# A change to a kernel

A Trainium2 kernel in raw Bass. Each change is traced through the code before it is run; then its result is given, and at the end why.

## The inputs

From the reference program:

~~~python
kernel_name = 'mk_xattn_ffn_d4_seqx_r8_a664a6'
~~~

The reference program's inputs, by name, type and shape:

~~~text
x: float32 [8, 128, 128]
ctx_1024: float32 [8, 128, 128]
mask_Bx1xSxS2_bk0: bool [8, 1, 128, 128]
L0_xattn_Wq: float32 [128, 128]
L0_xattn_Wk: float32 [128, 128]
L0_xattn_Wv: float32 [128, 128]
L0_xattn_Wo: float32 [128, 128]
L0_ffn_Ws: float32 [128, 8]
L0_ffn_bs: float32 [8]
L0_ffn_W1: float32 [8, 128, 512]
L0_ffn_b1: float32 [8, 512]
L0_ffn_W2: float32 [8, 512, 128]
L0_ffn_b2: float32 [8, 128]
L1_xattn_W_q: float32 [128, 128]
L1_xattn_W_k: float32 [128, 128]
L1_xattn_W_v: float32 [128, 128]
L1_xattn_W_proj: float32 [128, 128]
L1_xattn_b_proj: float32 [128]
L1_ffn_w_gate: float32 [384, 128]
L1_ffn_w_up: float32 [384, 128]
L1_ffn_w_down: float32 [128, 384]
L2_xattn_Wq: float32 [128, 128]
L2_xattn_bq: float32 [128]
L2_xattn_Wkv: float32 [128, 256]
L2_xattn_bkv: float32 [256]
L2_xattn_Wo: float32 [128, 128]
L2_xattn_bo: float32 [128]
L2_ffn_centroids: float32 [8, 128]
L2_ffn_ln_g: float32 [8, 128]
L2_ffn_ln_b: float32 [8, 128]
L2_ffn_W1: float32 [8, 128, 512]
L2_ffn_b1: float32 [8, 512]
L2_ffn_W2: float32 [8, 512, 128]
L2_ffn_b2: float32 [8, 128]
L3_xattn_Wq: float32 [16, 128, 8]
L3_xattn_bq: float32 [16, 8]
L3_xattn_Wk: float32 [16, 128, 8]
L3_xattn_bk: float32 [16, 8]
L3_xattn_Wv: float32 [16, 128, 8]
L3_xattn_bv: float32 [16, 8]
L3_xattn_Wo: float32 [128, 128]
L3_xattn_bo: float32 [128]
L3_ffn_routers: float32 [4, 128, 16]
L3_ffn_W1: float32 [16, 128, 512]
L3_ffn_W2: float32 [16, 512, 128]
~~~

## The kernel

This version passes the check below. Parts that the changes do not touch are left out, as marked.

~~~python
import concourse.bass as bass
from concourse import mybir
from contextlib import ExitStack
F32 = mybir.dt.float32
BF16 = mybir.dt.bfloat16
I32 = mybir.dt.int32
U32 = mybir.dt.uint32
U8 = mybir.dt.uint8
ALU = mybir.AluOpType
ACT = mybir.ActivationFunctionType
AX = mybir.AxisListType
P = 128
B = 8
D = 128
# ... lines 15 to 65 left out
        self.before, self.par = before, par
# ... lines 67 to 80 left out
def build(nc, a, out):
    ctx = ExitStack()
    with ctx:
# ... lines 84 to 86 left out
        def S(name):
            if name not in sems:
                sems[name] = ctx.enter_context(nc.semaphore(name))
            return sems[name]
# ... lines 91 to 102 left out
        oT = sb("oT", [P, P])
# ... lines 104 to 125 left out
        wo = sb("wo", [P, 4, D])
# ... lines 127 to 171 left out
        before = sb("before", [P, E16 + 1])
# ... lines 173 to 195 left out
        tok = sb("tok", [P, NG], I32)
        wslot = sb("wslot", [P, NG])
        xs = sb("xs", [P, 2, D])
        xsT = sb("xsT", [P, 2, P])
        hb = sb("hb", [P, F])
        oU = hb
        hs = sb("hs", [P, F])
        hT = sb("hT", [P, F])
        ys = sb("ys", [P, 2, D])
        kv = sb("kv", [P, len(BITS)], I32)
        kvm = sb("kvm", [P, WHOLE])
        lowf = sb("lowf", [P, 2])
        tbits = sb("tbits", [P, 4], I32)
        low, base, delta, cand = (tbits[:, n:n + 1] for n in range(4))
        cnt = sb("cnt", [P, 1])
        enough = sb("enough", [P, 1], BF16)
        idx = sb("idx", [P, E8], I32)
        idxf = sb("idxf", [P, E8])
        rv = sb("rv", [P, E8])
        xn2 = scr[:, 2048:3072].rearrange("p (b d) -> p b d", b=B)
        toki = scr[:, 0:B * P].bitcast(I32)
        tokf = scr[:, 1024:1024 + B * P]
        oh = scr[:, 2048:4096].rearrange("p (a t) -> p a t", a=2)
        b1z = hT[:, 0:FC * E8 * (2 * E8 - 1)].rearrange("p (c e z) -> p c e z", c=FC, e=E8)
        lnz = hs[:, 0:E8 * (2 * E8 - 1)].rearrange("p (e z) -> p e z", e=E8)
        b1rows = hb[0:E8, :]
        KTf = KT[:, :, :, :].rearrange("p c b k -> p (c b k)")
        W1d = [KTf[:, 0:2 * F], KTf[:, 2 * F:4 * F], scr[:, 7296:7296 + 2 * F],
               b2r[:, :, :].rearrange("p e d -> p (e d)")]
        W1x = [KTf[:, 0:2 * F], KTf[:, 2 * F:4 * F], x[:, :, :].rearrange("p b d -> p (b d)"),
               b2r[:, :, :].rearrange("p e d -> p (e d)")]
        W2d = [b1r[:, 2 * n:2 * n + 2, :].rearrange("p u f -> p (u f)") for n in range(4)]
        xsg = scr[:, 0:1024].rearrange("p (a d) -> p a d", a=XG)
        ysg = scr[:, 1024:1024 + NG * D].rearrange("p (a d) -> p a d", a=NG)
        yt = scr[:, 3072:4096].rearrange("p (b d) -> p b d", b=B)
        lane1 = scr[:, 4096:4608].bitcast(BF16).rearrange("p (s b) -> p s b", b=B)
        hsg = scr[:, 4608:5632].rearrange("p (a f) -> p a f", a=2)
        hTg = scr[:, 5632:6656].rearrange("p (a f) -> p a f", a=2)
        group1 = scr[:, 6656:6656 + B * NG // 2].bitcast(BF16).rearrange("p (b g) -> p b g", b=B)
        tokg = scr[:, 6720:6720 + B * NG].bitcast(BF16).rearrange("p (b n g) -> p b n g", b=B, n=2)
        rows = scr[:, 0:NG * RW].rearrange("p (g c) -> p g c", g=NG)
        lanen = scr[:, 3120:3888].bitcast(BF16).rearrange("p (s b) -> p s b", b=NG)
        groupn = scr[:, 3888:3960].bitcast(BF16).rearrange("p (b g) -> p b g", b=NG)
        fromg = scr[:, 3960:4104].bitcast(BF16).rearrange("p (b n g) -> p b n g", b=NG, n=2)
        wg = scr[:, 4104:4320].bitcast(BF16).rearrange("p (b g n) -> p b g n", b=NG, n=3)
        offs = sb("offs", [P, 2, NG])
        zrow = sb("zrow", [P, 2, 2 * NG], BF16)
        padrow = sb("padrow", [P, RW])
        ids = sb("ids", [P, B, RW - 2 * D])
        padded = sb("padded", [P, NG])
        xn_d = nc.dram_tensor("xn_d", (B * P + P, D), F32, kind="Internal").ap()
        ya_d = nc.dram_tensor("ya_d", (B * P + NG * P, D), F32, kind="Internal").ap()
        yb_d = nc.dram_tensor("yb_d", (B * P + NG * P, D), F32, kind="Internal").ap()
        xr_d = nc.dram_tensor("xr_d", (B * P + P, RW), F32, kind="Internal").ap()
        y0_d = nc.dram_tensor("y0_d", (NG * P + P, RW), F32, kind="Internal").ap()
        y1_d = nc.dram_tensor("y1_d", (NG * P + P, RW), F32, kind="Internal").ap()
        rows_from = [xr_d, y0_d, y1_d, y0_d]
        rows_to = [y0_d, y1_d, y0_d]
        wqT = sb("wqT", [P, 3, QF])
        wqTf = wqT[:, :, :].rearrange("p n k -> p (n k)")
        ranked = wqTf[:, 0:NG * E16]
        ohT = wqTf[0:E8, 0:B * P]
        erevn = wqTf[:, NG * E16:2 * NG * E16].rearrange("p (b e) -> p b e", b=NG)
        wsc = sb("wsc", [P, 36])
        wrc = sb("wrc", [P, 36])
        am = sb("am", [P, 7])
        qs = sb("qs", [P, 4, 2])
        qo = sb("qo", [P, 3, 2])
        QG, QU, QV = (scr[:, QC * B * P * n:QC * B * P * (n + 1)].rearrange("p (c t) -> p c t", c=QC) for n in range(3))
        QGi, QUi, QVi = (t.bitcast(I32) for t in (QG, QU, QV))
        PAIRS = [slice(2 * c, 2 * c + 2) for c in range(QC)]
        GU = [(0, 0, 0), (1, 2, 0), (2, 4, 0), (0, 1, 1), (1, 3, 1), (2, 5, 1)]
        magic, unmagic = wrc[:, 0:1], wrc[:, 1:2]
        psum = ctx.enter_context(nc.psum_tensor("psum", [P, 8, 512], F32))
        bank = [psum[:, n, :] for n in range(8)]
        ROUTERS = {0: rw[:, 0, :], 2: rw[:, 1, :], 3: rw16[:, 0, :]}
        Mpf = Mp[:, :, :].rearrange("p h r -> p (h r)")
        def turned(i):
            return bank[2 if i == B - 1 else 7]
        def outs(i):
# ... lines 276 to 281 stand in the diff
        OB = {1: 0, 2: 1, 3: 2}
        WU = 4
        def pair(u):
            return psum[:, u:u + 2, :].rearrange("p a n -> p (a n)")
        PAD = [("wq", 0, 0), ("wk", 0, 1), ("wq", 2, 2), ("wk", 2, 3), ("wq", 3, 4), ("wk", 3, 5)]
        def pool_rstd(pool, link, n, i):
            t = slice(PARTS[n][i].start, PARTS[n][i].stop)
            pool.wait_ge(S("var_ready"), part(n, i))
            if n == XL[1]:
                link(pool, pool.tensor_tensor(rstd[:, t], mv[:, t, 1], eps1[:, t], ALU.add))
            else:
                link(pool, pool.tensor_scalar(rstd[:, t], mv[:, t, 1], EPS, None, ALU.add))
            pool.tensor_tensor(rstd[:, t], rstd[:, t], half[:, t], ALU.pow).then_inc(S("rstd_ready"), 1)
        def pool_two_norms(pool, link, n, i):
            t = slice(PARTS[n][i].start, PARTS[n][i].stop)
            pool.wait_ge(S("var_ready"), part(n, i))
            pool.tensor_scalar(rstd[:, t], mv[:, t, 1], EPS, None, ALU.add)
            link(pool, pool.tensor_scalar(s2[:, t], mv[:, t, 1], 1.0 + EPS, EPS * EPS, ALU.mult, ALU.add))
            pool.tensor_tensor(rstds[:, :, t], rstds[:, :, t],
                               half[:, t].unsqueeze(1).to_broadcast([P, 2, t.stop - t.start]), ALU.pow
                               ).then_inc(S("rstd_ready"), 1)
            pool.wait_ge(S("rstd_ready"), part(n, i))
            pool_shift(pool, link, s2, t)
        def pool_shift(pool, link, by, t):
            link(pool, pool.tensor_tensor(m2[:, t], mv[:, t, 0], by[:, t], ALU.mult))
            pool.tensor_scalar(m2[:, t], m2[:, t], -1.0, None, ALU.mult).then_inc(S("norm2_ready"), 1)
        def pool_attention(pool, L, tiles):
            n0 = B * L
            for i in tiles:
                if i == KB and L in OB:
                    pool.wait_ge(S("ld_bo"), 16 * 5)
                    pool.tensor_tensor(x[:, :, :], x[:, :, :], bo[:, OB[L], :].unsqueeze(1).to_broadcast([P, B, D]), ALU.add
                                       ).then_inc(S("x_biased"), 1)
                for c in range(2):
                    pool.wait_ge(S("k_copied"), 4 * L + 2 * (i // 4) + c + 1)
                    if i >= KB:
                        pool.wait_ge(S("weights_ps1"), n0 + i - KB + 1)
                    pool.tensor_tensor(Km[:, i % KB, c, :, :], KT[:, c, i, :].unsqueeze(1).to_broadcast([P, 2, P]),
                                       hmask2[:, :].unsqueeze(2).to_broadcast([P, 2, P]), ALU.mult
                                       ).then_inc(S(f"km_ready{c}"), 1)
        def act_xT(act, L, k):
            t = XT_PARTS[k]
            act.wait_ge(S("xT_ps"), 5 * CHOICE[L] + k + 2)
            act.activation(xnT[:, P * t.start:P * t.stop], bank[XT_BANK[k]][:, 0:P * len(t)], ACT.Copy
                           ).then_inc(S("xT_copied"), 1)
        def act_attention(act, L):
            n0 = B * L
            def copy_queries(which):
                for n in which:
                    h, c = n // 2, n % 2
                    act.wait_ge(S("q_ps"), 4 * L + n + 1)
                    act.activation(QT[:, c, 4 * h:4 * h + 4, :].rearrange("p b k -> p (b k)"), bank[4 + n],
                                   ACT.Identity, bias=bcol[:, L, c:c + 1]).then_inc(S("q_copied"), 1)
            def exp(i, c):
                act.wait_ge(S(f"weights_ps{c}"), n0 + i + 1)
                if i > 1:
                    act.wait_ge(S(f"av_ps{c}"), n0 + i - 1)
                act.activation(PT[i % 2][:, c, :], pair(WU), ACT.Exp, scale=SCALE
                               ).then_inc(S(f"exp{c}"), 1)
            def copy_oU(i):
                act.wait_ge(S("av_ps1"), n0 + i + 1)
                if i > 0:
                    act.wait_ge(S("avs_ps"), n0 + i)
                act.activation(oU[:, :], bank[6], ACT.Copy).then_inc(S("oU_copied"), 1)
            def copy_oT(i):
                act.wait_ge(S("oT_ps"), n0 + i + 1)
                act.activation(oT[:, :], outs(i)[:, 0:P], ACT.Copy).then_inc(S("oT_copied"), 1)
            if L != 2:
                act_keys(act, L, 4)
            for n in range(2):
                act.wait_ge(S("xnT_ps"), 2 * XT[L] + n + 1)
                act.activation(xnT[:, 512 * n:512 * n + 512], bank[6 * n], ACT.Copy).then_inc(S("xnT_copied"), 1)
                if n == 0 or L == 0:
                    copy_queries(range(2 * n, 2 * n + 2))
            for i in range(B + 2):
                if i < B:
                    exp(i, 0)
                if i == 0 and L > 0:
                    copy_queries(range(2, 4))
                if 0 < i <= B:
                    copy_oU(i - 1)
                if i > 1:
                    copy_oT(i - 2)
                if i >= B and L in CHOICE:
                    for k in range(2 * (i - B), 2 * (i - B) + 2):
                        act_xT(act, L, k)
                if i < B:
                    exp(i, 1)
        def tile_stats(dve, tiles, src):
            for b in tiles:
                last = dve.bn_stats(stats[:, b, :], src[:, b, :])
            return last
        def part_variance(dve, link, n, i, last):
            link(dve, last)
            for b in PARTS[n][i]:
                last = dve.bn_aggr(mv[:, b, :], stats[:, b, :])
            last.then_inc(S("var_ready"), 1)
        def normalise_tiles(dve, n, i, src, dst, tiles):
            dve.wait_ge(S("rstd_ready"), part(n, i))
            for b in tiles:
                dve.tensor_scalar(dst[:, b, :], src[:, b, :], mv[:, b, 0:1], rstd[:, b:b + 1],
                                  ALU.subtract, ALU.mult).then_inc(S("xn_ready"), 1)
        def sum_and_normalise(dve, link, n, add):
            for i, tiles in enumerate(HALVES):
                add(i)
                part_variance(dve, link, n, i, tile_stats(dve, tiles, x))
            for i, tiles in enumerate(HALVES):
                normalise_tiles(dve, n, i, x, xn, tiles)
        def dve_values(dve, L):
            if L > 0:
                dve.wait_ge(S("ld_bo"), 16 * 5)
            for n in range(2):
                dve.wait_ge(S("v_ps"), 2 * L + n + 1)
                src = bank[2 + n].rearrange("p (b h d) -> p b h d", b=4, h=H)
                dst = Va[:, 4 * n:4 * n + 4, :, 0:DH]
                if L in VB:
                    for b in range(4):
                        last = dve.tensor_tensor(dst[:, b], src[:, b],
                                                 bv[:, VB[L], :].rearrange("p (h d) -> p h d", h=H), ALU.add)
                else:
                    last = dve.tensor_copy(dst, src)
            last.then_inc(S("v_copied"), 1)
        def dve_attention(dve, link, L):
            n0 = B * L
            def shifted_queries(i):
                dve.wait_ge(S("max_ps"), n0 + i + 1)
                if i > 0:
                    dve.wait_ge(S("weights_ps1"), n0 + i)
                dve.tensor_tensor(Qa[:, :, :], max_bank(i)[:, 0:256].rearrange("p (c q) -> p c q", c=2), QT[:, :, i, :],
                                  ALU.add).then_inc(S("qa_ready"), 1)
            def normalise(i):
                dve.wait_ge(S("avs_ps"), n0 + i + 1)
                avs = turned(i).rearrange("p (h n) -> p h n", h=H)
                link(dve, dve.reciprocal(rs[:, :].unsqueeze(2), avs[:, :, DH:DH + 1]))
                dve.tensor_tensor(o_sb[:, :].rearrange("p (h d) -> p h d", h=H), avs[:, :, 0:DH],
                                  rs[:, :].unsqueeze(2).to_broadcast([P, H, DH]), ALU.mult
                                  ).then_inc(S("o_ready"), 1)
            def zeros(i, c):
                dve.wait_ge(S(f"scores{c}"), n0 + i + 1)
                dve.tensor_scalar(ind[:, i % 2, c, :], pair(2 * c), 0.0, FILL, ALU.is_equal, ALU.mult
                                  ).then_inc(S(f"zeros{c}"), 1)
            def maxima(i, c):
                dve.wait_ge(S(f"masked{c}" if L == 0 else f"scores{c}"), n0 + i + 1)
                dve.tensor_reduce(Mpe[:, :, :, :, c, DH],
                                  pair(2 * c).rearrange("p (r b j k) -> p r b j k", r=2, b=2, j=2), AX.X, ALU.max, negate=True
                                  ).then_inc(S(f"max{c}"), 1)
            def residual(i):
                dve.wait_ge(S("proj_ps"), n0 + i + 1)
# ... lines 430 to 436 stand in the diff
                dve.scalar_tensor_tensor(rwc[:, CHOICE[L], 0:E], bank[4][:, 256:256 + E], -1.0 / D, ROUTERS[L],
                                         ALU.mult, ALU.add).then_inc(S("router_centred"), 1)
            n = XL[L] + 1
            if L < 3:
                dve_values(dve, L)
            if L == 0:
                zeros(0, 0)
                zeros(0, 1)
            maxima(0, 0)
            maxima(0, 1)
            shifted_queries(0)
            if L == 0:
                zeros(1, 0)
                zeros(1, 1)
            else:
                maxima(1, 0)
            for i in range(B + 2):
                if i + 1 < B and L == 0:
                    maxima(i + 1, 0)
                if i + 1 < B:
                    maxima(i + 1, 1)
                if i >= B:
                    dve.wait_ge(S("x_res"), n0 + i - 2)
                    last = tile_stats(dve, [i - 3], x)
                if i == B:
                    part_variance(dve, link, n, 0, last)
                    if L in CHOICE:
                        centre_router()
                    normalise(B - 1)
                if i == B + 1:
                    normalise_tiles(dve, n, 0, x, xn, range(0, EARLY if L in CHOICE else 6))
# ... lines 468 to 477 stand in the diff
                    else:
                        maxima(i + 2, 0)
                if 0 < i < B:
                    normalise(i - 1)
                if i + 2 < B and L == 0:
                    zeros(i + 2, 1)
            dve.wait_ge(S("x_res"), n0 + B)
            part_variance(dve, link, n, 1, tile_stats(dve, [B - 1], x))
            if L not in CHOICE:
                normalise_tiles(dve, n, 1, x, xn, PARTS[n][1])
        def normalise_rest(dve, L):
            n = XL[L] + 1
            if L < 3:
                normalise_tiles(dve, n, 0, x, xn, range(EARLY, 6))
            normalise_tiles(dve, n, 1, x, xn, PARTS[n][1])
        def unread(pe, b, n):
            for _ in range(n):
                pe.matmul(bank[b], identb[:, :], spareb, start=True, stop=True)
        def unread_beside(pe, n):
            for _ in range(n):
                pe.matmul(bank[6][:, 256:512], identb[:, :], spareb[:, 0:256], start=False, stop=True, skip_group_check=True)
        def pe_xnT(pe, ready, n):
            for b in range(B):
                if b == ENDED[0].stop:
                    unread(pe, 5, 5)
                pe.wait_ge(S(ready), n + b + 1)
                ins = pe.transpose(bank[b // 4][:, P * (b % 4):P * (b % 4) + P], xn[:, b, :], ident[:, :])
                if b % 4 == 3:
                    ins.then_inc(S("xnT_ps"), 1)
        def pe_values(pe, L):
            for b in range(B):
                ins = pe.matmul(bank[2 + b // 4][:, P * (b % 4):P * (b % 4) + P], ctxT[:, P * b:P * b + P],
                                wv[:, L, :], start=True, stop=True)
                if b % 4 == 3:
                    ins.then_inc(S("v_ps"), 1)
        def pe_keys_ahead(pe, L):
            for n in range(4):
                h, c = n // 2, n % 2
                pe.matmul(bank[2 + n], wk[:, L, HC * c:HC * c + HC, :].rearrange("p h r -> p (h r)"),
                          ctxT[:, 512 * h:512 * h + 512], start=True, stop=True).then_inc(S("k_ps"), 1)
        def act_keys(act, L, first):
            for n in range(4):
                h, c = n // 2, n % 2
                act.wait_ge(S("k_ps"), 4 * L + n + 1)
                act.activation(KT[:, c, 4 * h:4 * h + 4, :].rearrange("p b k -> p (b k)"), bank[first + n],
                               ACT.Identity, bias=bcol[:, 4 + L, c:c + 1]).then_inc(S("k_copied"), 1)
        def pe_attention(pe, L):
            n0 = B * L
            if L == 1:
                pe.wait_ge(S("ld_wv"), 96)
                pe.wait_ge(S("fill_ready"), 1)
                pe.wait_ge(S("w_pad"), len(PAD))
                pe.wait_ge(S("late_copied"), 1)
            if L == 2:
                pe.wait_ge(S("b1_copied"), 2)
            if L == 3:
                pe.wait_ge(S("y_ready"), M0.nb + M1.nb)
                pe.wait_ge(S("hT_copied"), M0.nb + M1.nb)
            def project(w, src, n):
                h, c = n // 2, n % 2
                return pe.matmul(bank[4 + n], w[:, L, HC * c:HC * c + HC, :].rearrange("p h r -> p (h r)"),
                                 src[:, 512 * h:512 * h + 512], start=True, stop=True)
            def phase(p):
                i, e = p // 2, p % 2
                j, d = (p - 3) // 2, (p - 3) % 2
                scoring, weighing = i < B, 0 <= j < B
                if scoring and i > 0:
                    pe.wait_ge(S(f"max{e}"), n0 + i)
                if weighing and d == 0:
                    pe.wait_ge(S("qa_ready"), n0 + j + 1)
                    if j > 0:
                        pe.wait_ge(S("exp1"), n0 + j)
                if weighing and d == 1:
                    pe.wait_ge(S("exp0"), n0 + j + 1)
                for c in range(2):
                    if scoring:
                        if i == 0:
                            pe.wait_ge(S("q_copied"), 4 * L + c + 1)
                        pe.wait_ge(S(f"km_ready{c}"), n0 + i + 1)
                        for r in range(2):
                            rows = slice(32 * (2 * r + e), 32 * (2 * r + e) + 32)
                            ins = pe.matmul(bank[2 * e + r][:, 2 * P * c:2 * P * c + 2 * P], QT[rows, c, i, :],
                                            Km[rows, i % KB, c, :, :].rearrange("p v k -> p (v k)"),
                                            start=c == 0, stop=L > 1, skip_group_check=True)
                        if c == 1 and L != 1:
                            ins.then_inc(S(f"scores{e}"), 1)
                    if weighing:
                        for v in range(2):
                            for r in range(2):
                                rows = slice(32 * (2 * r + d), 32 * (2 * r + d) + 32)
                                k = P * (2 * c + v)
                                ins = pe.matmul(bank[WU + r][:, k:k + P], Km[rows, j % KB, c, v, :], Qa[rows, c, :],
                                                start=c == 0 and v == 0, stop=L > 1, skip_group_check=True)
                        if c == 1 and L > 1:
                            ins.then_inc(S(f"weights_ps{d}"), 1)
                if weighing and L == 1:
                    for r in range(2):
                        ins = pe.matmul(bank[WU + r].rearrange("p (j q) -> p j q", j=4), fill[:, j, :],
                                        identb[:, :].unsqueeze(1).to_broadcast([P, 4, P]),
                                        start=False, stop=True, skip_group_check=True)
                    ins.then_inc(S(f"weights_ps{d}"), 1)
                if scoring and L == 1:
                    for r in range(2):
                        ins = pe.matmul(bank[2 * e + r].rearrange("p (j k) -> p j k", j=4), identb[:, :],
                                        fill[:, i, :].unsqueeze(1).to_broadcast([P, 4, P]),
                                        start=False, stop=True, skip_group_check=True)
                    ins.then_inc(S(f"scores{e}"), 1)
            def mask_weights(j, d):
                for r in range(2):
                    for v in range(HV):
                        k = P * (HV * r + v)
                        ins = pe.matmul(bank[WU + r][:, P * v:P * v + P], ind[:, j % 2, d, k:k + P], identb[:, :],
                                        start=False, stop=True, skip_group_check=True)
                ins.then_inc(S(f"weights_ps{d}"), 1)
            def mask_zeros(i, c):
                pe.wait_ge(S(f"zeros{c}"), i + 1)
                for r in range(2):
                    ins = pe.matmul(bank[2 * c + r], identb[:, :], ind[:, i % 2, c, 512 * r:512 * r + 512],
                                    start=False, stop=True, skip_group_check=True)
                ins.then_inc(S(f"masked{c}"), 1)
            def turn_maxima(i):
                for c in range(2):
                    pe.wait_ge(S(f"max{c}"), n0 + i + 1)
                if i > 1:
                    pe.wait_ge(S("oU_copied"), n0 + i - 1)
                for c in range(2):
                    ins = pe.transpose(max_bank(i)[:, P * c:P * c + P], Mpf[:, P * c:P * c + P], ident[:, :])
                ins.then_inc(S("max_ps"), 1)
            def attend(i, c):
# ... lines 607 to 612 stand in the diff
                    p, g = 32 * (2 * r + v), 2 * c + b
                    ins = pe.matmul(bank[6][p:p + DH + 1, P * g:P * g + P], Va[:, i, h, :],
                                    PT[i % 2][:, c, P * j:P * j + P], start=True, stop=True)
# ... lines 616 to 622 stand in the diff
                ins.then_inc(S("avs_ps"), 1)
            def out_transpose(i):
                pe.wait_ge(S("o_ready"), n0 + i + 1)
# ... lines 626 to 632 stand in the diff
                    pe.wait_ge(S("xn_ready"), XR[L] + b + 1)
                    ins = pe.transpose(bank[6 * n][:, P * (b % 4):P * (b % 4) + P], xn[:, b, :], ident[:, :])
                ins.then_inc(S("xnT_ps"), 1)
            def queries(n):
                pe.wait_ge(S("xnT_copied"), 2 * XT[L] + n // 2 + 1)
                pe.wait_ge(S("k_copied"), 4 * L + n + 1)
                project(wq, xnT, n).then_inc(S("q_ps"), 1)
            if L == 2:
                unread(pe, 5, 12)
            else:
                for n in range(2):
                    project(wk, ctxT, n).then_inc(S("k_ps"), 1)
                pe_values(pe, L)
                if L == 1:
                    pe.wait_ge(S("x_combined"), 2)
                for n in range(2, 4):
                    project(wk, ctxT, n).then_inc(S("k_ps"), 1)
            if L == 3:
                pe.wait_ge(S("x_plus"), 1)
                unread(pe, 0, 14)
            turn(0)
            queries(0)
            queries(1)
            if L == 0:
                pe.wait_ge(S("k_copied"), 4 * L + 3)
                turn(1)
            phase(0)
            if L == 0:
                queries(2)
            pe.wait_ge(S("v_copied"), L + 1)
            phase(1)
            if L > 0:
                pe.wait_ge(S("k_copied"), 4 * L + 3)
                turn(1)
            if L == 0:
                queries(3)
                pe.wait_ge(S("q_copied"), 4 * L + 4)
                pe.wait_ge(S("consts"), 1)
                for c in range(2):
                    mask_zeros(0, c)
            phase(2)
            turn_maxima(0)
            def batch_with_zeros(i):
                phase(2 * i + 3)
                if i + 1 < B:
                    mask_zeros(i + 1, 0)
                mask_weights(i, 0)
                if i > 0:
                    attend(i - 1, 0)
                    attend(i - 1, 1)
                if i > 1:
# ... lines 684 to 696 stand in the diff
            def batch(i):
                phase(2 * i + 3)
                if i == 0:
                    queries(2)
                    queries(3)
                if i == B - 1 and L == 1:
                    unread(pe, 0, 4)
                if i > 0:
                    attend(i - 1, 0)
                    attend(i - 1, 1)
                if i > 1:
                    out_transpose(i - 2)
                phase(2 * i + 4)
                if i == 0:
                    pe.wait_ge(S("q_copied"), 4 * L + 4)
                if i > 1:
                    out_project(i - 2)
                if i + 1 < B:
                    turn_maxima(i + 1)
                if i == 0:
                    unread(pe, 7, 2)
                if i == B - 1:
                    if L == 1:
                        unread(pe, 0, 2)
                    attend(i, 0)
                if i > 0:
                    turn_outputs(i - 1)
            for i in range(B):
                if L == 0:
                    batch_with_zeros(i)
                else:
                    batch(i)
            def turn_x(k):
                t = XT_PARTS[k]
                pe.wait_ge(S("x_res"), n0 + t.stop)
                for b in t:
                    ins = pe.transpose(bank[XT_BANK[k]][:, P * (b - t.start):P * (b - t.start) + P], x[:, b, :], ident[:, :])
                ins.then_inc(S("xT_ps"), 1)
            def sum_router():
                pe.wait_ge(S("consts"), 3)
                pe.wait_ge(*{0: (S("ld_b0"), 64), 2: (S("late_copied"), 2), 3: (S("ld_rw16"), 16)}[L])
                E = ROUTERS[L].shape[-1]
                pe.matmul(bank[4][:, 256:256 + E], ones[:, :], ROUTERS[L], start=True, stop=True
                          ).then_inc(S("xT_ps"), 1)
            def logits(k):
                E = ROUTERS[L].shape[-1]
                pe.wait_ge(S("router_centred"), CHOICE[L] + 1)
                pe.wait_ge(S("xT_copied"), 4 * CHOICE[L] + k + 1)
                for b in XT_PARTS[k]:
                    ins = pe.matmul(bank[4][:, E * b:E * b + E], xnT[:, P * b:P * b + P], rwc[:, CHOICE[L], 0:E],
                                    start=True, stop=True)
                if k == len(XT_PARTS) - 1:
                    ins.then_inc(S("logits"), 1)
            attend(B - 1, 1)
            out_transpose(B - 2)
            if L == 0:
                pe.wait_ge(S("fill_ready"), 1)
            if L in CHOICE:
                sum_router()
                turn_x(0)
            else:
                unread(pe, 0, 2)
            turn_outputs(B - 1)
            out_project(B - 2)
            if L in CHOICE:
                turn_x(1)
                unread(pe, 6, 2)
            else:
                unread(pe, 0, 4)
            out_transpose(B - 1)
            if L in CHOICE:
                logits(0)
            else:
                unread(pe, 0, 2)
            out_project(B - 1)
            if L in CHOICE:
                turn_x(2)
                logits(1)
                turn_x(3)
                logits(2)
# ... lines 777 to 1097 left out
        def act_later_weights(act):
# ... lines 1099 to 1102 left out
            act.activation(wo[:, 1, :], bank[2][:, 3 * P:4 * P], ACT.Copy).then_inc(S("late_copied"), 1)
# ... lines 1104 to 1241 left out
        def pe_quantised(pe):
# ... lines 1243 to 1264 left out
            pe.wait_ge(S("oU_copied"), 2 * B)
# ... lines 1266 to 1926 left out
        def _(sp):
# ... lines 1928 to 1937 left out
            for e in range(2):
                sp.dma_start(wo[64 * e:64 * e + 64, 0, :], by_slot(a["L0_xattn_Wo"])[e]).then_inc(S("ld_wv0"), 16)
# ... lines 1940 to 1961 left out
            for L in (2, 3):
                for e in range(2):
                    sp.dma_start(wo[64 * e:64 * e + 64, L, :], by_slot(a[f"L{L}_xattn_Wo"])[e]).then_inc(S("ld_wv"), 16)
# ... lines 1965 to 2006 left out
            for t in ENDED:
                sp.wait_ge(S("x_res"), 3 * B + t.stop)
# ... lines 2009 to 2214 left out
~~~

## The check

Each version is built for the chip and then run in the instruction-level simulator with its race detector on. The run must end, and the outputs must be finite and agree with the reference within bounds. A version can fail by a data race, a semaphore race, a deadlock, NaN or inf, wrong values, a read of memory that it has not written, or a refusal by the build. The simulator fills memory that was never written with NaN and refuses most reads of bytes that still belong to an earlier tile.

## Change 1, to the kernel above

~~~diff
--- before.py
+++ after.py
@@ -276,6 +276,10 @@
             return bank[3 if i == B - 1 else 7]
         def max_bank(i):
             return bank[7 if i == 0 else 6]
+        def beside_maxima(L, i):
+            return L in (0,) and i < B - 3
+        def projected(L, i):
+            return bank[6][:, 256:256 + D] if beside_maxima(L, i) else outs(i)[:, P:2 * P]
         by_slot = lambda ap: ap.rearrange("(m e k) n -> e m k n", m=4, e=2)
         Mpe = Mp[:, :, :].rearrange("p (c r e j) w -> p r c j e w", c=2, r=2, e=2)
         VB = {2: 0, 3: 1}
@@ -430,7 +434,7 @@
                 if L in OB and i == 0:
                     dve.wait_ge(S("x_biased"), L)
                 xi = x[:, i, :]
-                dve.tensor_tensor(xi, xi, outs(i)[:, P:2 * P], ALU.add).then_inc(S("x_res"), 1)
+                dve.tensor_tensor(xi, xi, projected(L, i), ALU.add).then_inc(S("x_res"), 1)
             def centre_router():
                 E = ROUTERS[L].shape[-1]
                 dve.wait_ge(S("xT_ps"), 5 * CHOICE[L] + 1)
@@ -468,10 +472,12 @@
                 if 2 < i < B:
                     dve.wait_ge(S("x_res"), n0 + i - 2)
                     last = tile_stats(dve, [i - 3], x)
-                if i > 1:
+                if i > 1 and L > 0:
                     residual(i - 2)
                 if i + 1 < B:
                     shifted_queries(i + 1)
+                if i > 1 and L == 0:
+                    residual(i - 2)
                 if i + 2 < B:
                     if L == 0:
                         zeros(i + 2, 0)
@@ -607,6 +613,8 @@
                 pe.wait_ge(S(f"exp{c}"), n0 + i + 1)
                 if c == 0 and i > 0:
                     pe.wait_ge(S("oU_copied"), n0 + i)
+                if c == 0 and beside_maxima(L, i - 2) and i > 1:
+                    pe.wait_ge(S("x_res"), n0 + i - 1)
                 for j in range(HC):
                     r, b, v = j // 4, j // 2 % 2, j % 2
                     h = HC * b + 4 * r + 2 * c + v
@@ -616,7 +624,7 @@
                 ins.then_inc(S(f"av_ps{c}"), 1)
             def turn_outputs(i):
                 pe.wait_ge(S("oU_copied"), n0 + i + 1)
-                if 0 < i < B - 1:
+                if 0 < i < B - 1 and not beside_maxima(L, i - 1):
                     pe.wait_ge(S("x_res"), n0 + i)
                 for g in range(4):
                     ins = pe.transpose(turned(i)[:, P * g:P * g + P], oU[:, P * g:P * g + P], ident[:, :])
@@ -626,7 +634,9 @@
                 pe.transpose(outs(i)[:, 0:P], o_sb[:, :], ident[:, :]).then_inc(S("oT_ps"), 1)
             def out_project(i):
                 pe.wait_ge(S("oT_copied"), n0 + i + 1)
-                pe.matmul(outs(i)[:, P:2 * P], oT[:, :], wo[:, L, :], start=True, stop=True
+                if beside_maxima(L, i):
+                    pe.wait_ge(S("oU_copied"), n0 + i + 2)
+                pe.matmul(projected(L, i), oT[:, :], wo[:, L, :], start=True, stop=True
                           ).then_inc(S("proj_ps"), 1)
             def turn(n):
                 for b in HALVES[n]:
@@ -684,13 +694,13 @@
                     out_transpose(i - 2)
                 if i + 1 < B:
                     mask_zeros(i + 1, 1)
-                if i > 1:
-                    out_project(i - 2)
                 phase(2 * i + 4)
                 mask_weights(i, 1)
                 if i + 1 < B:
                     turn_maxima(i + 1)
-                else:
+                if i > 1:
+                    out_project(i - 2)
+                if i + 1 == B:
                     attend(i, 0)
                 if i > 0:
                     turn_outputs(i - 1)
~~~

### Trace

1. The hunks, in order.
 - Helpers: `beside_maxima(L, i)` is true for L = 0 and i = 0..4 (B − 3 = 5). `projected` then gives `bank[6][:, 256:384]`, otherwise `outs(i)[:, 128:256]` (bank 7, or bank 3 for i = 7).
 - `residual` reads `projected(L, i)`.
 - The DVE loop at L = 0 runs `shifted_queries(i + 1)` before `residual(i - 2)`.
 - `attend(i, 0)` gains a wait on `x_res`.
 - `turn_outputs` drops its `x_res` wait when tile i − 1 was projected into bank 6.
 - `out_project` gains a wait on `oU_copied` and writes `projected`.
 - `batch_with_zeros` moves `out_project(i - 2)` from before `phase(2 * i + 4)` to after `turn_maxima(i + 1)`; `else` becomes `if i + 1 == B`.

2. Shapes and operands. The new output is [128, 128] fp32 in one 2 KiB bank, columns 256..383. `max_bank(i)` for i > 0 is bank 6, columns 0..255, so no bytes coincide. A PE write and a DVE PSUM read are both legal; `residual` has one PSUM input and one SBUF input.

3. Does `start=True` in bank 6 destroy an accumulation? The Trainium skill on PSUM says that such a matmul clears bits over the whole bank but leaves data. Bank 6 holds finished `attend` outputs (`start=True, stop=True`) or transposes, with nothing left to accumulate. The maxima at columns 0..255 survive. Closed.

4. Does `out_project` overwrite unread attention output? In batch 2, `attend(1, 0)` and `attend(1, 1)` fill bank 6. `out_project(0)` then waits `oU_copied` ≥ 2, which is `copy_oU(1)`. In batch 6, `out_project(4)` waits for 6, which is `copy_oU(5)`. Both match the latest `attend(i - 1)`. Closed.

5. Does a later `attend` overwrite an unread projection? `attend(2, 0)` in batch 3 waits `x_res` ≥ 1, set by `residual(0)`. `attend(4, 0)` waits ≥ 3, set by `residual(2)`. The last case, `attend(6, 0)` in batch 7, waits ≥ 5, set by `residual(4)`. The guard `i > 1` excludes negative tiles. `turn_maxima` follows those attends on PE, so it comes after the same reads. Closed.

6. Is the dropped wait in `turn_outputs` still needed? `turn_outputs(1)` overwrites bank 7 in batch 2. The last output written there is o-transpose 0, read by `copy_oT(0)`; `out_project(0)` earlier in that PE stream waited `oT_copied` ≥ 1. The projection is no longer in bank 7. For `turn_outputs(6)`, tile 5 is back in bank 7 and `x_res` ≥ 6 is kept. `turn_outputs(7)` uses bank 2. Closed.

7. Deadlock, middle trip i = 3. DVE waits `max_ps` ≥ 5 in `shifted_queries(4)`. PE reaches `turn_maxima(4)` after:
 - `attend(2, 0)`, needing `x_res` ≥ 1 from DVE trip 2;
 - `out_transpose(1)`, needing `o_ready` ≥ 2 from `normalise(1)` in trip 2;
 - `mask_zeros(4, 1)`, needing zeros from trip 2;
 - `max0` and `max1` ≥ 5, from the start of trip 3.
 All precede the DVE wait. `shifted_queries(4)` also waits `weights_ps1` ≥ 4, from `mask_weights(3, 1)`, which is issued before `turn_maxima(4)`.
 `out_project(1)` needs `oT_copied` ≥ 2; ACT trip 3 reaches `copy_oT(1)` after `exp(3, 0)` and `copy_oU(2)`, both fed by work already issued. No cycle.

8. Last trips. At i = 6 PE runs `turn_maxima(7)`, `out_project(4)`, `turn_outputs(5)`; DVE runs `shifted_queries(7)`, then `residual(4)`. At i = 7 there is no `turn_maxima`; `out_project(5)` writes bank 7 and `attend(7, 0)` follows. The `if i + 1 == B` is equivalent to the old `else`. Tiles 6 and 7 project after the loop, unchanged. The `x_res` count stays in tile order; statistics at trip i want i − 2, given in trip i − 1. Closed.

9. Is `oT` rewritten while the delayed projection reads it? `copy_oT(i - 1)` waits for `out_transpose(i - 1)` in the next batch, after `out_project(i - 2)` on PE. The Trainium skill's TensorE page says matmuls complete in program order. Closed.

10. New neighbours on bank 6: may PE write it while another engine reads it? PE runs
 `ins.then_inc(S("max_ps"), 1)` at the end of `turn_maxima(i + 1)`, then `out_project(i - 2)` into bank 6. DVE, released by that same `max_ps`, runs `shifted_queries`, reading `max_bank(i)[:, 0:256]`, also bank 6.
 For i = 2: `turn_maxima(3)` sets `max_ps` = 4; DVE starts reading bank 6 columns 0..255. PE waits only `oT_copied` ≥ 1 and `oU_copied` ≥ 2, both from ACT, then writes columns 256..383. Neither semaphore depends on `shifted_queries(3)`. The release of that read is `qa_ready` ≥ 4, first waited on in `phase(7)` of batch 3, after `out_project(0)`.

11. Could another edge order them? On DVE, `residual(0)` waits `proj_ps` but sits after `shifted_queries(3)`, so it holds back nothing earlier. `turn_maxima(3)` already waited `oU_copied` ≥ 2, so the added wait is no barrier. `oT_copied` may be satisfied well before, since `out_transpose(0)` is issued ahead of `phase(8)`. The pair is unordered in every batch 2..6.

12. Is that a fault, with disjoint columns? The Trainium skill on PSUM says that a TensorE write against a VectorE read in one bank and 32-partition quadrant collides even at disjoint columns, raises an error and corrupts reads. Both accesses cover all 128 partitions, hence every quadrant. The previous placement wrote bank 7, whose readers were held by `oT_copied`, `o_ready` and `x_res`; it never met the maxima's bank.

13. Weighing. Byte-level ordering, counts and deadlock all close. The one open pair is `out_project(i - 2)` on PE against `shifted_queries(i + 1)` on DVE in bank 6, five times at L = 0. It is unordered on every schedule; physical overlap is likely because both become ready at the end of `turn_maxima`. The forecast is a data race in the form of a PSUM bank conflict; the remaining doubt is whether the detector judges by bank or by bytes.

Verdict before the run: it fails with a data race (chance of passing: 33 in 100).

### Result

The version failed with a data race.

~~~text
PsumBankConflict: PSUM bank conflict (core 0): DVE READ(psum) and the earlier PE WRITE(psum) both use PSUM bank 6, partitions 0-31, and nothing orders them: the earlier instruction is PE instruction #227 and engine DVE is only synchronized with PE instructions through #226.
Prior Instruction I-7845 :  PE Matmult wait:S[oU_copied]>=2 out=[dt.float32@psum_set+3328:[[4096, 128], [1, 128]]] in=[dt.float32@wo_set:[[512, 128], [1, 128]], dt.float32@oT_set:[[128, 128], [1, 128]]] start_tensor_calc=True stop_tensor_calc=True tile_size=(128, 128) tile_position=(0, 0)  update:S[proj_ps]++1
Current Instruction I-4018 : DVE TensorTensor wait:S[weights_ps1]>=3 out=[dt.float32@Qa_set:[[256, 128], [1, 256]]] in=[dt.float32@psum_set+3072:[[4096, 128], [1, 256]], dt.float32@scr_set+2432:[[9216, 128], [1024, 2], [1, 128]]] op=AluOpType.add  update:S[qa_ready]++1
~~~

## Trying a fix

Step 10 found it. DVE's `weights_ps1>=3`, `psum_set+3072` read is `shifted_queries(3)`; PE's #227, `oU_copied>=2`, `psum_set+3328` write is `out_project(0)`, retargeted by `projected`. DVE knows only #226. `out_project(i)` must await `qa_ready` at n0 + i + 4, keeping the bank-6 placement.

~~~diff
--- before.py
+++ after.py
@@ -637,4 +637,5 @@
                 if beside_maxima(L, i):
                     pe.wait_ge(S("oU_copied"), n0 + i + 2)
+                    pe.wait_ge(S("qa_ready"), n0 + i + 4)
                 pe.matmul(projected(L, i), oT[:, :], wo[:, L, :], start=True, stop=True
                           ).then_inc(S("proj_ps"), 1)
~~~

The wait puts each of the five writes after `shifted_queries(i + 3)`. Counts run from 4 to 8. That read needs `turn_maxima(i + 3)` and `mask_weights(i + 2, 1)`, both issued before the projection, and DVE reaches it before `residual(i)`, so no cycle appears. The later `attend` already waits for `x_res`. The remaining risk is a hidden ordering that rested on the projection's old position, in a left-out part; it looks small. Chance of passing: 88 in 100.

The patched version passed the check.

The pass confirms that the `qa_ready` wait closes the reported pair; the patched version was not run on a chip. It is a cure: PE writes bank 6 only after `shifted_queries(i + 3)` has read it, and the projection stays there. What it gives up is the overlap of that read with `out_project(i)` and with `turn_outputs(i + 1)` queued behind it. Issuing `out_project(i - 2)` ahead of `turn_maxima(i + 1)` would also order the pair, because `max_ps` would then be incremented after the projection.

## Why change 1 failed

The deciding rule, from the PSUM skill page and the message, is that PE and DVE must be ordered per bank and quadrant, even on disjoint columns. Before the change these projections went to bank 7, so this pair did not exist. A chip would be harmed whenever the two overlap: that page reports `PSUM_COLLISION` and wrong reads (not run).

The trace in hindsight. The forecast was right. Steps 10 to 12 decided it.

Step 10 is false at "`phase(7)` of batch 3": `qa_ready` >= 4 needs j = 3, which is `phase(9)`; `phase(7)` belongs to batch 2 and waits for 3. The wait still comes after `out_project(0)`, so the finding holds.

Step 12 is false at "it never met the maxima's bank": `max_bank(0)` is bank 7. That use was closed by `qa_ready` >= 1 in `phase(3)`, ahead of any `out_project`.

The result settles step 13's doubt: for PE against DVE in PSUM the checker judges by bank and quadrant, not bytes. The trace named no second fault, and the patched version showed none.

To carry over. When a matmul output moves into a PSUM bank and quadrant that another engine reads or writes, check that semaphores order each such access either after the matmul or before it; disjoint columns are no protection within a bank and quadrant.
